# A change to a kernel

A Trainium2 kernel in raw Bass. Each change is traced through the code before it is run; then its result is given, and at the end why.

## The inputs

From the reference program:

~~~python
kernel_name = 'mk_conv_preact_d2_conv_nchw128_r2_985831'
~~~

The reference program's inputs, by name, type and shape:

~~~text
x: float32 [16, 64, 64, 64]
L0_conv_w_in: float32 [128, 64]
L0_conv_b_in: float32 [128]
L0_conv_kg_w1: float32 [128, 128]
L0_conv_kg_b1: float32 [128]
L0_conv_kg_w2: float32 [1152, 128]
L0_conv_kg_b2: float32 [1152]
L0_conv_w_out: float32 [64, 128]
L0_conv_b_out: float32 [64]
L1_conv_w_off: float32 [18, 64, 3, 3]
L1_conv_b_off: float32 [18]
L1_conv_w_mask: float32 [9, 64, 3, 3]
L1_conv_b_mask: float32 [9]
L1_conv_w_def: float32 [64, 64, 3, 3]
L1_conv_w_1x1: float32 [64, 91, 1, 1]
L1_conv_b_1x1: float32 [64]
L1_conv_bn_gamma: float32 [64]
L1_conv_bn_beta: float32 [64]
L1_conv_bn_mean: float32 [64]
L1_conv_bn_var: float32 [64]
~~~

## The kernel

This version passes the check below. Parts that the changes do not touch are left out, as marked.

~~~python
from contextlib import ExitStack
import concourse.bass as bass
from concourse import mybir
F32 = mybir.dt.float32
I32 = mybir.dt.int32
ALU = mybir.AluOpType
ACT = mybir.ActivationFunctionType
B, C, H, W = 16, 64, 64, 64
HID = 2 * C
PIX = H * W
KK = 9
CH = 512
NCH = PIX // CH
ROWS = CH // W
TILES = CH // 128
NT = PIX // 128
PW = W + 2
TR = H + 1
REC = 2 * C
OM = 41
MROW = 32
EPS = 1e-5
PE_TAPS = 6
CONV_STEPS = KK - PE_TAPS
KERNEL_STEPS = 7 + PE_TAPS
PAIRS = KK // 2
GROUPS = PAIRS + 1
COPIES = GROUPS + 1
# ... lines 29 to 39 stand in the diff
)
def is_first(n):
    return isinstance(n, int) and n == 0
def group(b, g, plan, sample, steps):
    done = 0
    for units, step in plan:
        if units > done:
            sample(b, g, done, units)
            done = units
        name, _, number = step.partition(" ")
        if name in steps:
            steps[name](b, g, int(number or 0))
    if done < KK:
        sample(b, g, done, KK)
# ... lines 54 to 60 stand in the diff
    x = ins["x"].rearrange("b c h w -> b c (h w)")
    y = out.rearrange("b c h w -> b c (h w)")
    with ExitStack() as ctx:
        def sb(name, shape, dt=F32):
            return ctx.enter_context(nc.sbuf_tensor(name, shape, dt))
        def ps(name):
            return ctx.enter_context(nc.psum_tensor(name, [128, CH], F32))
        def sem(name):
            return ctx.enter_context(nc.semaphore(name))
        ident = sb("ident", [128, 128])
        pair2 = sb("pair2", [128, 128])
        grid = sb("grid", [128, NT, 2 * KK])
        base = sb("base", [128, B])
# ... lines 74 to 77 left out
        w_om = sb("w_om", [128, 6, OM])
        w_1x1a = sb("w_1x1a", [C, C])
        w_last = sb("w_last", [C + OM, C])
# ... lines 81 to 87 left out
        half_bom = sb("half_bom", [OM, 1])
# ... lines 89 to 98 left out
        xb = sb("xb", [128, 2, PIX])
        xh = sb("xh", [128, PW, PW])
        n0_z = sb("n0_z", [128, 2, CH])
        n0, zs, th = n0_z, n0_z[0:C, 0, :], n0_z[0:C, 1, :]
        mr0 = sb("mr0", [128, 2])
        kb = sb("kb", [128, KK])
        diag = sb("diag", [128, PE_TAPS, 128])
        uc = sb("uc", [128, 2, CH])
        stat1 = sb("stat1", [128, NCH, 6])
        aggr1 = sb("aggr1", [128, 2])
        gmean1 = sb("gmean1", [128, 1])
        dev1 = sb("dev1", [128, 1])
        sq1 = sb("sq1", [128, 1])
# ... lines 112 to 121 stand in the diff
        fl = sb("fl", [128, NT, 2 * KK])
        w0 = sb("w0", [128, NT, 2 * KK])
        ti = sb("ti", [128, NT, 2 * KK], I32)
        cat = sb("cat", [128, 2, PIX])
        idx = sb("idx", [128, 2 * NCH, KK, TILES], I32)
        wgt = sb("wgt", [128, 2 * NCH, KK, TILES, 4])
        w_def = wgt[:, :, :, :, :].rearrange("p g k t d -> p (g k t d)")[0:C, 0:KK * C]
        ixu = sb("ixu", [128, 2, KK, TILES], I32)
        gat = sb("gat", [128, KK, TILES * 2 * REC])
        pairs = sb("pairs", [128, PAIRS, TILES, 2 * C])
        single = sb("single", [128, TILES // 2, 2 * C])
        val = sb("val", [128, 2, CH])
        oc = sb("oc", [C, CH])
        mish = [uc, gat[:, 1, :].rearrange("p (j c) -> p j c", j=2)]
        tap_ps = [ps("tap_ps0"), ps("tap_ps1")]
        z_ps = ps("z_ps")
        xh_ps = ps("xh_ps")
        yo_ps = ps("yo_ps")
        tr_ps = ps("tr_ps")
        om_ps = ps("om_ps")
        wgt_ps = ps("wgt_ps")
# ... lines 143 to 149 stand in the diff
        x_in = [sem("x_in_lower"), sem("x_in_upper")]
        x_stat_done, kernel_dve, kernel_pe, kernel_act = sem("x_stat_done"), sem("kernel_dve"), sem("kernel_pe"), sem("kernel_act")
        n0_done, xh_mm, xh_done = sem("n0_done"), sem("xh_mm"), sem("xh_done")
        conv, taps_mm = sem("conv"), sem("taps_mm")
        clip, mished = sem("clip"), sem("mished")
        exp_done, ln_done, tanh_done = sem("exp_done"), sem("ln_done"), sem("tanh_done")
# ... lines 156 to 164 stand in the diff
        ixu_done = sem("ixu_done")
        gathered = [sem(f"gathered{k}") for k in range(KK)]
        wgt_done = sem("wgt_done")
        scaled, summed, tap_mm, tap_done, z_mm = sem("scaled"), sem("summed"), sem("tap_mm"), sem("tap_done"), sem("z_mm")
        zs_done, th_done, mul_done, oc_done, oc_out = (sem("zs_done"), sem("th_done"), sem("mul_done"),
                                                       sem("oc_done"), sem("oc_out"))
        tick = {"pe": tick_pe, "act": tick_act, "dve": tick_dve, "pool": tick_pool}
        def held(eng, who, s, v):
            eng.wait_ge(s, v)
            eng.sem_inc(tick[who], 1)
        WEIGHTS = {
            "ident": ident[:, :], "pair2": pair2[:, :],
            "grid": grid[:, :, :], "base": base[:, :], "w_in": w_in[:, :], "w_out": w_out[:, :],
            "kg_w1": kg_w1[:, :], "kg_w2": kg_w2[:, :, :], "w_om": w_om[:, :, :], "w_def": w_def,
            "w_1x1a": w_1x1a[:, :], "w_cat": w_last[C:C + OM, :], "vec": vec[:, :], "b_1x1": b_1x1[:, :],
# ... lines 180 to 183 left out
        b_om, gamma, beta = vec[0:OM, 3:4], vec[0:C, 4:5], vec[0:C, 5:6]
        bn_mean, bn_var = vec[0:C, 6:7], vec[0:C, 7:8]
        def span(c):
            return bass.ds(c * CH, CH)
        def steps_ps(n):
            return z_ps if isinstance(n, int) and n == 1 else xh_ps
        def pairs_back(n):
            return 1 if is_first(n) else 0
        def inner(buf, lo, hi, r0, c0):
            return buf[lo:hi, bass.ds(r0, ROWS), c0:c0 + W]
# ... lines 194 to 201 stand in the diff
                if not is_first(n):
                    sp.wait_ge(x_in[h], n * 16)
# ... lines 204 to 217 stand in the diff
                sp.dma_start(dst, oc[:, :]).then_inc(oc_out, 16)
            load_x(0, 1)
# ... lines 220 to 230 stand in the diff
            with sp.Fori(0, NCH // 2) as s:
                store_chunks(0, s)
            def image(b, more, load):
                if load:
                    sp.wait_ge(np_done, b * 2 + 2)
                    load_x(b + 2, 1)
                with sp.Fori(0, 4) as g:
# ... lines 238 to 247 left out
                    store_chunks(b + 1, 3)
                store_out(b, 6)
                store_out(b, NCH - 1)
                if load:
                    load_x(b + 2, 0)
            with sp.Fori(0, B - 2) as b:
                image(b, True, True)
# ... lines 255 to 272 stand in the diff
                        q = b * NCH + two * 2 + i
                        held(pool, "pool", ixu_done, q + 1)
                        for k in range(KK):
                            held(pool, "pool", summed, q * KK + (k + 1))
                            for t in range(TILES):
                                pool.indirect_dma_start(gat[:, k, t * 2 * REC:(t + 1) * 2 * REC], None, table_rows,
                                                        bass.IndirectOffsetOnAxis(ixu[:, i, k, t:t + 1], 0)).then_inc(gathered[k], 16)
            with pool.Fori(0, B) as b:
                image(b)
        @block.tensor
        def _(pe):
            pe.sem_inc(xh_mm, 2)
            pe.sem_inc(yo_mm, 2)
            pe.sem_inc(tr_mm, 2)
            pe.sem_inc(px_mm, 2)
            pe.sem_inc(tap_mm, GROUPS)
            pe.sem_inc(z_mm, 2)
            pe.wait_ge(weights_in, ALL_WEIGHTS)
            def x_mean(n):
                pe.wait_ge(kernel_dve, n * KERNEL_STEPS + 1)
                pe.matmul(steps_ps(n)[:, MEAN:MEAN + 1], pair2[C:, :], aggr0[C:, 0:1], start=True, stop=True).then_inc(kernel_pe, 1)
            def x_var(n):
                pe.wait_ge(kernel_dve, n * KERNEL_STEPS + 4)
                pe.matmul(steps_ps(n)[:, VAR:VAR + 1], pair2[C:, :], sq0[C:, :], start=True, stop=True).then_inc(kernel_pe, 1)
            def x_norm(n):
                pe.wait_ge(kernel_dve, n * KERNEL_STEPS + 6)
                pe.matmul(steps_ps(n)[:, POOL:POOL + 1], w_in[C:, :], dev0[C:, :], start=True, stop=True).then_inc(kernel_pe, 1)
            def hidden_units(n):
# ... lines 301 to 307 left out
            def hidden(n, s):
                held(pe, "pe", x1_done, n * NCH + 1)
                held(pe, "pe", rec_done, n * NCH + 1)
                held(pe, "pe", om_act, n * NCH + 2)
                held(pe, "pe", px_done, n * NCH + 1)
                for j in range(2):
# ... lines 314 to 316 left out
                    pe.matmul((xh_ps, yo_ps)[j][:, :], w_in[C:, :], n0[C:, j, :], start=True, stop=True).then_inc(xh_mm, 1)
            def taps(n, s, j, buf=0):
                held(pe, "pe", xh_done, n * NCH + (NCH + 2))
                held(pe, "pe", kernel_dve, n * KERNEL_STEPS + KERNEL_STEPS)
                if not is_first(n) or s > 1:
                    held(pe, "pe", mished, n * NCH + s * 2 + (j - 1) - 2 * pairs_back(n))
                for k in range(PE_TAPS):
                    m = pe.matmul(conv_ps[buf][j][:, :], diag[:, k, :], inner(xh, 0, 128, (s * 2 + j) * ROWS + k // 3, k % 3),
                                  start=(k == 0), stop=(k == PE_TAPS - 1))
                m.then_inc(taps_mm, 1)
            def project(n, s, buf=0):
                for j in range(2):
                    q = n * NCH + s * 2 + j
                    pe.wait_ge(mished, q + 1)
                    pe.wait_ge(x1_done, n * NCH + s * 2 + 1)
                    pe.matmul((xh_ps, yo_ps)[j][:, :], w_out[:, :], mish[buf][:, j, :], start=True, stop=True).then_inc(yo_mm, 1)
            def group_mean(n):
                pe.wait_ge(gn_dve, n * GN_STEPS + 1)
                pe.matmul(xh_ps[:, 0:1], pair2[:, :], aggr1[:, 0:1], start=True, stop=True).then_inc(gn_pe, 1)
            def group_var(n):
# ... lines 337 to 358 stand in the diff
                for t in range(2 * TILES):
                    m = pe.transpose(xh_ps[:, t * OM:(t + 1) * OM], omc[:, t // TILES, t % TILES * 128:(t % TILES + 1) * 128], ident[0:OM, 0:OM])
                m.then_inc(px_mm, 2)
            def transposes(q, p):
                pe.wait_ge(summed, q * KK + (KK + min(2 * p + 2, KK)))
                pe.wait_ge(tap_done, q * COPIES + (2 if p == 0 else p + 1))
                for t in range(TILES if p < PAIRS else TILES // 2):
                    m = pe.transpose(tap_ps[p % 2][:, t * 128:(t + 1) * 128], pairs[:, p, t, :] if p < PAIRS else single[:, t, :], ident[:, :])
                m.then_inc(tap_mm, 1)
            def product(b, g, p):
# ... lines 369 to 371 left out
                if p == PAIRS:
                    held(pe, "pe", cat_done, (b + 1) * NCH)
# ... lines 374 to 376 left out
                else:
                    pe.matmul(z_ps[0:C, :], w_last[:, :], cat[0:C + OM, b % 2, span(g)], start=False, stop=True).then_inc(z_mm, 1)
            def sample(b, g, lo=0, hi=KK):
                q = b * NCH + g
                for k in range(lo, hi):
# ... lines 382 to 386 left out
                        transposes(q, PAIRS)
                        product(b, g, PAIRS - 1)
                        product(b, g, PAIRS)
            x_mean(0)
            x_var(0)
            x_norm(0)
            hidden_units(0)
# ... lines 394 to 421 stand in the diff
                    x_var(1)
                if s == 2:
                    x_norm(1)
                    hidden_units(1)
                    kernels(1)
            def image(b, more, further):
                steps = {"taps": lambda b, g, i: taps(b + 1, g, i), "project": lambda b, g, i: project(b + 1, g),
                         "group_mean": lambda b, g, i: group_mean(b + 1), "group_var": lambda b, g, i: group_var(b + 1),
                         "last_row": lambda b, g, i: last_row(b + 1), "to_table": lambda b, g, i: to_table(b + 1, i),
                         "offsets": lambda b, g, i: offsets(b + 1, i, i % 2), "to_pixels": lambda b, g, i: to_pixels(b + 1, i)} if more else {}
                if further:
                    steps["hidden"] = lambda b, g, i: hidden(b + 2, i)
                    steps["x_mean"] = lambda b, g, i: x_mean(b + 2)
                    steps["x_var"] = lambda b, g, i: x_var(b + 2)
                    steps["x_norm"] = lambda b, g, i: x_norm(b + 2)
                    steps["hidden_units"] = lambda b, g, i: hidden_units(b + 2)
# ... lines 438 to 447 left out
            with pe.Fori(0, B - 2) as b:
                image(b, True, True)
            image(B - 2, True, False)
            image(B - 1, False, False)
        @block.scalar
        def _(act):
            act.sem_inc(xh_done, 2)
            act.sem_inc(px_done, 1)
            act.sem_inc(tap_done, 2)
            act.sem_inc(zs_done, 1)
            act.sem_inc(rec_done, 1)
            act.sem_inc(om_act, 2)
# ... lines 460 to 462 left out
            def x_var(n):
                act.wait_ge(kernel_pe, n * 5 + 2)
                act.activation(std0[:, :], steps_ps(n)[:, VAR:VAR + 1], ACT.Sqrt, bias=eps_c[:, :]).then_inc(kernel_act, 1)
            def x_norm(n):
                act.wait_ge(kernel_pe, n * 5 + 3)
                act.activation(pooled[:, :], steps_ps(n)[:, POOL:POOL + 1], ACT.Identity, bias=b_in).then_inc(kernel_act, 1)
            def hidden_units(n):
                act.wait_ge(kernel_pe, n * 5 + 4)
                act.activation(hcx[:, :], steps_ps(n)[:, UNITS:UNITS + 1], ACT.Relu, bias=kg_b1).then_inc(kernel_act, 1)
            def hidden(n, s):
                held(act, "act", conv, n * (NCH * CONV_STEPS) + 1)
                for j in range(2):
                    held(act, "act", xh_mm, n * NCH + s * 2 + (j + 3))
                    act.activation(inner(xh, 0, 128, (s * 2 + j) * ROWS + 1, 1), (xh_ps, yo_ps)[j][:, :].rearrange("p (r w) -> p r w", r=ROWS),
# ... lines 477 to 486 left out
                    act.activation(u[:, j, :], u[:, j, :], ACT.Ln, bias=one_c[:, :]).then_inc(ln_done, 1)
            def tanh(n, s, buf=0):
                u = mish[buf]
                for j in range(2):
                    act.wait_ge(ln_done, n * NCH + s * 2 + (j + 1))
                    act.activation(u[:, j, :], u[:, j, :], ACT.Tanh).then_inc(tanh_done, 1)
            def group_var(n):
# ... lines 494 to 511 stand in the diff
                bank = (om_ps, yo_ps)[j]
                act.wait_ge(om_mm, q + 1)
                act.wait_ge(px_mm, q + 1)
                if not is_first(n) or c > 1:
                    act.wait_ge(cat_done, q - j)
                act.activation(omc[0:MROW, j, :], bank[0:MROW, :], ACT.Identity, bias=b_om[0:MROW, :])
                act.activation(omc[MROW:OM, j, :], bank[MROW:OM, :], ACT.Tanh, bias=half_bom[MROW:OM, :], scale=0.5).then_inc(om_act, 1)
                act.wait_ge(om_act, q + 3)
# ... lines 520 to 530 stand in the diff
                    held(act, "act", math, (b + indices) * MATH_STEPS)
                    held(act, "act", gathered[KK - 1], q * (16 * TILES))
                    act.activation(ixu[:, bass.ds((q + 1) % 2, 1), :, :].rearrange("p o k t -> p (o k t)"),
                                   idx[:, bass.ds((q + 1) % (2 * NCH), 1), :, :].rearrange("p o k t -> p (o k t)"), ACT.Copy).then_inc(ixu_done, 1)
                for k in range(lo, hi):
                    if k % 2 == 0 and k > 0:
                        p = k // 2 - 1
                        act.wait_ge(tap_mm, q * GROUPS + (GROUPS + p + 1))
                        act.wait_ge(z_mm, q * GROUPS + (p + 1))
                        act.activation(val[:, p % 2, :], tap_ps[p % 2][:, :], ACT.Copy).then_inc(tap_done, 1)
                    if k == KK - 1:
                        act.wait_ge(tap_mm, q * GROUPS + 2 * GROUPS)
                        for h in range(2):
                            act.activation(cat[0:C, b % 2, span(g)].rearrange("p (t h x) -> p t h x", h=2, x=128)[:, :, h, :],
                                           tap_ps[PAIRS % 2][C * h:C * h + C, 0:CH // 2].rearrange("p (t x) -> p t x", x=128), ACT.Copy).then_inc(tap_done, 1)
                if hi < KK:
                    return
                act.wait_ge(z_mm, q * GROUPS + (GROUPS + 2))
# ... lines 549 to 552 left out
            def sample_last(b, g, lo, hi):
                sample(b, g, lo, hi, 2)
            def sample_end(b, g, lo, hi):
                sample(b, g, lo, hi, 0)
            x_var(0)
            x_norm(0)
            hidden_units(0)
            act.wait_ge(cleared, 2)
            for s in range(NCH // 2):
                hidden(0, s)
            for s in range(NCH // 2):
                exp(0, s, s % 2)
                ln(0, s, s % 2)
                tanh(0, s, s % 2)
# ... lines 567 to 586 stand in the diff
                    x_norm(1)
                    hidden_units(1)
# ... lines 589 to 595 stand in the diff
                    steps["x_var"] = lambda b, g, i: x_var(b + 2)
                    steps["x_norm"] = lambda b, g, i: x_norm(b + 2)
                    steps["hidden_units"] = lambda b, g, i: hidden_units(b + 2)
                group(b, 0, PLAN_FIRST, sample, steps)
                with act.Fori(1, 4) as g:
                    group(b, g, PLAN_BLOCK0, sample, steps)
                group(b, 4, PLAN_NORM, sample, steps)
                for i in range(3):
# ... lines 604 to 606 left out
            with act.Fori(0, B - 2) as b:
                image(b, True, True)
            image(B - 2, True, False)
            image(B - 1, False, False)
        @block.vector
        def _(dve):
            dve.sem_inc(x1_done, 1)
            dve.sem_inc(oc_done, 1)
            dve.sem_inc(conv, 1)
            dve.sem_inc(n0_done, 1)
            dve.sem_inc(summed, KK)
# ... lines 618 to 626 left out
            def x_stats(n, s):
                held(dve, "dve", x_in[1], n * 16 + 16)
                for j in range(2):
                    dve.bn_stats(stat0[C:, bass.ds(s * 2 + j, 1), :].rearrange("p o s -> p (o s)"), xb[C:, n % 2, span(s * 2 + j)]).then_inc(x_stat_done, 1)
            def x_mean(n):
                held(dve, "dve", x_stat_done, n * NCH + NCH)
                dve.bn_aggr(aggr0[C:, :], stat0[C:, :, :].rearrange("p c s -> p (c s)")).then_inc(kernel_dve, 1)
            def x_var(n):
# ... lines 635 to 640 left out
            def x_norm(n):
# ... lines 642 to 646 left out
            def kernels(n):
# ... lines 648 to 651 left out
                for k in range(PE_TAPS):
                    dve.tensor_scalar(diag[:, k, :], ident[:, :], kb[:, k:k + 1], None, ALU.mult).then_inc(kernel_dve, 1)
            def convolve(n, s, row, buf=0):
                if row == PE_TAPS // 3:
                    held(dve, "dve", xh_done, n * NCH + (NCH + 2))
                q0 = n * NCH + s * 2
                for k in range(3 * row, 3 * row + 3):
                    for j in range(2):
                        acc = conv_ps[buf][j][:, :].rearrange("p (r w) -> p r w", r=ROWS)
                        src = inner(xh, 0, 128, (s * 2 + j) * ROWS + k // 3, k % 3)
                        if k == PE_TAPS:
                            dve.wait_ge(taps_mm, q0 + (j + 1))
                        else:
                            dve.wait_ge(conv, q0 * CONV_STEPS + (2 * (k - PE_TAPS) + j))
                        dve.scalar_tensor_tensor(acc, src, kb[:, k:k + 1], acc, ALU.mult, ALU.add).then_inc(conv, 1)
                if row < 2:
                    return
                for j in range(2):
                    if not is_first(n):
                        dve.wait_ge(yo_mm, q0 + (j + 1))
                    elif s > 1:
                        dve.wait_ge(yo_mm, q0 + (j - 1))
                    dve.wait_ge(conv, q0 * CONV_STEPS + (2 * CONV_STEPS + j))
                    dve.tensor_scalar(mish[buf][:, j, :], conv_ps[buf][j][:, :], 20.0, None, ALU.min).then_inc(clip, 1)
            def project(n, s, buf=0):
                for j in range(2):
                    dve.wait_ge(tanh_done, n * NCH + s * 2 + (j + 1))
                    dve.tensor_tensor(mish[buf][:, j, :], mish[buf][:, j, :], conv_ps[buf][j][:, :], ALU.mult).then_inc(mished, 1)
            def residual(n, s):
                held(dve, "dve", x_in[0], n * 16 + 16)
                for j in range(2):
                    q = n * NCH + s * 2 + j
                    own = xb[:, n % 2, span(s * 2 + j)]
                    held(dve, "dve", yo_mm, q + 3)
                    dve.scalar_tensor_tensor(own, (xh_ps, yo_ps)[j][:, :], b_out, own, ALU.add, ALU.add).then_inc(x1_done, 1)
                    held(dve, "dve", x1_done, q + 2)
                    dve.bn_stats(stat1[:, bass.ds(s * 2 + j, 1), :].rearrange("p o s -> p (o s)"), own).then_inc(st_done, 1)
            def group_mean(n):
                held(dve, "dve", st_done, n * NCH + NCH)
                dve.bn_aggr(aggr1[:, :], stat1[:, :, :].rearrange("p c s -> p (c s)")).then_inc(gn_dve, 1)
            def group_var(n):
                dve.wait_ge(gn_pe, n * 2 + 1)
                dve.tensor_copy(gmean1[:, :], xh_ps[:, 0:1]).then_inc(gn_dve, 1)
                dve.tensor_tensor(dev1[:, :], aggr1[:, 0:1], xh_ps[:, 0:1], ALU.subtract).then_inc(gn_dve, 1)
                dve.wait_ge(gn_dve, n * GN_STEPS + 3)
                dve.scalar_tensor_tensor(sq1[:, :], dev1[:, :], dev1[:, :], aggr1[:, 1:2], ALU.mult, ALU.add).then_inc(gn_dve, 1)
            def normalise(n, half):
                if half == 0:
                    dve.wait_ge(gn_act, n + 1)
                    dve.reciprocal(rstd1[:, :], std1[:, :]).then_inc(gn_dve, 1)
                    held(dve, "dve", gn_dve, n * GN_STEPS + 5)
                lo, r0 = half * C, 1 - half
                dve.tensor_scalar(np1[lo:lo + C, r0:r0 + H, 1:1 + W],
                                  xb[lo:lo + C, n % 2, :].rearrange("p (r w) -> p r w", r=H),
                                  gmean1[lo:lo + C, :], rstd1[lo:lo + C, :], ALU.subtract, ALU.mult).then_inc(np_done, 1)
            def points_of(n, part, counter, before, g0, groups):
# ... lines 708 to 710 left out
                slots = bass.ds((n % 2) * NCH + g0, groups)
                tiles = bass.ds(g0 * TILES, groups * TILES)
                if part == 0:
                    held(dve, "dve", px_done, n * NCH + (g0 + groups + 1))
                    then(1, dve.tensor_tensor(pt[:, tiles, :], px[:, tiles, 0:2 * KK], grid[:, tiles, :], ALU.add))
                    then(2, dve.tensor_scalar(pt[:, tiles, :], pt[:, tiles, :], -1.0, float(H), ALU.max, ALU.min))
# ... lines 717 to 720 left out
                if part == 1:
                    then(7, dve.tensor_scalar(fl[:, tiles, :], fl[:, tiles, :], float(H - 1), None, ALU.min))
                    then(8, dve.tensor_tensor(pt[:, tiles, :], pt[:, tiles, :], fl[:, tiles, :], ALU.subtract))
                    then(9, dve.tensor_scalar(w0[:, tiles, :], pt[:, tiles, :], -1.0, 1.0, ALU.mult, ALU.add))
                    then(10, dve.scalar_tensor_tensor(fl[:, tiles, 0:KK], fl[:, tiles, 0:KK], float(PW), fl[:, tiles, KK:2 * KK], ALU.mult, ALU.add))
                    then(11, dve.tensor_scalar(idx[:, slots, :, :].rearrange("p g k t -> p g t k"),
                                               fl[:, tiles, 0:KK].rearrange("p (g t) k -> p g t k", g=groups),
                                               base[:, bass.ds(n, 1)], None, ALU.add))
                if part == 2:
                    then(12, dve.tensor_tensor(w0[:, tiles, 0:KK], w0[:, tiles, 0:KK], px[:, tiles, MROW:OM], ALU.mult))
                    then(13, dve.tensor_tensor(pt[:, tiles, 0:KK], pt[:, tiles, 0:KK], px[:, tiles, MROW:OM], ALU.mult))
# ... lines 732 to 737 left out
            def points(n, part):
                points_of(n, part, math, n * MATH_STEPS, 0, NCH)
            def first_points(s, part):
                points_of(0, part, first_math, s * MATH_STEPS, 2 * s, 2)
            def add_corners(q, k):
                p, half = k // 2, k % 2
                if half == 0:
                    held(dve, "dve", tap_mm, q * GROUPS + (p + 1))
                total = pairs[:, p, :, half * C:half * C + C] if p < PAIRS else single[:, :, :].rearrange("p t (h c) -> p (t h) c", h=2)
# ... lines 747 to 749 left out
            def sample(b, g, lo=0, hi=KK):
                q = b * NCH + g
                if lo == 0:
                    held(dve, "dve", math, b * MATH_STEPS + MATH_STEPS)
                    held(dve, "dve", scaled, q * KK)
                    dve.tensor_copy(wgt_ps[:, 0:KK * TILES * 4], wgt[:, bass.ds(q % (2 * NCH), 1), :, :, :].rearrange("p o k t d -> p (o k t d)")).then_inc(wgt_done, 1)
                    held(dve, "dve", wgt_done, q + 1)
                for k in range(lo, hi):
# ... lines 758 to 765 left out
            def finish(b, g):
# ... lines 767 to 770 left out
                held(dve, "dve", oc_out, q * 16 + 16)
                dve.scalar_tensor_tensor(oc[:, :], th[:, :], 0.5, xb[0:C, b % 2, span(g)], ALU.mult, ALU.add).then_inc(oc_done, 1)
            for s in range(NCH // 2):
                x_stats(0, s)
            x_mean(0)
            x_var(0)
            x_norm(0)
# ... lines 778 to 796 stand in the diff
                step[0] += 1
                inst.then_inc(chain, 1)
                dve.wait_ge(chain, step[0])
            dve.wait_ge(weights_in, ALL_WEIGHTS)
            dve.wait_ge(set_pe, 1)
            then(dve.tensor_copy(w_pair[:, :, :].rearrange("p k c -> p (k c)"), tap_ps[0][:, 0:PAIRS * C]))
            then(dve.tensor_copy(w_last[0:C, :], tap_ps[0][0:C, PAIRS * C:GROUPS * C]))
            dve.sem_inc(set_dve, 1)
            dve.wait_ge(set_act, 1)
            then(dve.reciprocal(bn_scale[:, :], bn_tmp[:, :]))
            then(dve.tensor_tensor(bn_scale[:, :], bn_scale[:, :], gamma, ALU.mult))
            then(dve.tensor_tensor(bn_shift[:, :], b_1x1[:, :], bn_mean, ALU.subtract))
            then(dve.tensor_tensor(bn_shift[:, :], bn_shift[:, :], bn_scale[:, :], ALU.mult))
# ... lines 810 to 815 stand in the diff
            for part in range(3):
                first_points(0, part)
            x_var(1)
            for part in range(3):
                first_points(1, part)
            x_norm(1)
            for part in range(3):
# ... lines 823 to 828 left out
            dve.sem_inc(math, MATH_STEPS)
            def image(b, more, further):
                steps = {"convolve": lambda b, g, i: convolve(b + 1, g, i),
                         "project": lambda b, g, i: project(b + 1, g),
                         "residual": lambda b, g, i: residual(b + 1, g), "group_mean": lambda b, g, i: group_mean(b + 1),
                         "group_var": lambda b, g, i: group_var(b + 1), "normalise": lambda b, g, i: normalise(b + 1, i),
                         "points": lambda b, g, i: points(b + 1, i)} if more else {}
                if further:
                    steps["hidden"] = lambda b, g, i: hidden(b + 2, i)
                    steps["x_stats"] = lambda b, g, i: x_stats(b + 2, g)
                    steps["x_mean"] = lambda b, g, i: x_mean(b + 2)
                    steps["x_var"] = lambda b, g, i: x_var(b + 2)
                    steps["x_norm"] = lambda b, g, i: x_norm(b + 2)
                    steps["kernels"] = lambda b, g, i: kernels(b + 2)
                steps["finish"] = lambda b, g, i: finish(b, g - 1)
# ... lines 844 to 849 left out
                finish(b, NCH - 1)
            with dve.Fori(0, B - 2) as b:
                image(b, True, True)
            image(B - 2, True, False)
            image(B - 1, False, False)
def kernel(**inputs):
# ... lines 856 to 862 left out
    arrays["ident"] = np.eye(128, dtype=np.float32)
# ... lines 864 to 866 left out
    grid = np.zeros((128, NT, 2 * KK), np.float32)
    grid[:, :, 0:KK] = (2 * t[None, :, None] + p[:, None, None] // W - 1) + k[None, None, :] // 3
    grid[:, :, KK:] = (p[:, None, None] % W - 1) + k[None, None, :] % 3
    arrays["grid"] = grid
    arrays["base"] = np.tile((np.arange(B) % 2 * (TR * PW) + PW + 1).astype(np.float32), (128, 1))
# ... lines 872 to 877 left out
    w_om = np.zeros((2, C, 2, 3, OM), np.float32)
    for ky in range(3):
        w_om[ky % 2, :, ky // 2, :, 0:KK] = w_off[0::2, :, ky, :].transpose(1, 2, 0)
        w_om[ky % 2, :, ky // 2, :, KK:2 * KK] = w_off[1::2, :, ky, :].transpose(1, 2, 0)
        w_om[ky % 2, :, ky // 2, :, MROW:OM] = w_mask[:, :, ky, :].transpose(1, 2, 0)
    arrays["w_om"] = w_om.reshape(128, 6, OM)
    arrays["w_def"] = np.ascontiguousarray(get("L1_conv_w_def").reshape(C, C, KK).transpose(0, 2, 1)).reshape(C, KK * C)
    w_1x1 = get("L1_conv_w_1x1")[:, :, 0, 0]
    arrays["w_1x1a"] = np.ascontiguousarray(w_1x1[:, 0:C].T)
    w_cat = np.zeros((OM, C), np.float32)
    w_cat[0:KK] = w_1x1[:, C:C + 2 * KK:2].T
    w_cat[KK:2 * KK] = w_1x1[:, C + 1:C + 2 * KK:2].T
    w_cat[MROW:OM] = w_1x1[:, C + 2 * KK:].T
    arrays["w_cat"] = w_cat
    vec = np.zeros((128, 8), np.float32)
# ... lines 893 to 897 left out
    vec[MROW:OM, 3] = get("L1_conv_b_mask")
# ... lines 899 to 903 left out
    ins = {n: nc.dram_tensor("in_" + n, a.shape, mybir.dt.from_np(a.dtype), kind="ExternalInput").ap()
           for n, a in arrays.items()}
    out = nc.dram_tensor("out_0", (B, C, H, W), F32, kind="ExternalOutput").ap()
# ... lines 907 to 909 left out
~~~

## The check

Each version is built for the chip and then run in the instruction-level simulator with its race detector on. The run must end, and the outputs must be finite and agree with the reference within bounds. A version can fail by a data race, a semaphore race, a deadlock, NaN or inf, wrong values, a read of memory that it has not written, or a refusal by the build. The simulator fills memory that was never written with NaN and refuses most reads of bytes that still belong to an earlier tile.

## Change 1, to the kernel above

~~~diff
--- before.py
+++ after.py
@@ -29,11 +29,11 @@
 PLAN_FIRST = ((1, "taps 0"), (2, "taps 1"), (3, "convolve 2"), (4, "exp"), (5, "ln"), (6, "tanh"), (7, "x_stats"), (8, "project"), (KK, "residual"))
 PLAN_BLOCK0 = ((1, "finish"),) + PLAN_FIRST
 PLAN_NORM = ((1, "finish"), (1, "group_mean"), (2, "group_var"), (3, "normalise 0"), (4, "normalise 1"),
-             (4, "x_mean"), (5, "last_row"), (5, "stage 0"), (5, "x_var"), (6, "to_table 0"), (6, "x_norm"), (7, "offsets 0"), (7, "to_table 1"), (7, "hidden_units"),
+             (4, "x_mean"), (5, "last_row"), (5, "x_var"), (6, "to_table 0"), (6, "x_norm"), (7, "offsets 0"), (7, "to_table 1"), (7, "hidden_units"),
              (8, "kernels"), (8, "offsets 1"))
 PLAN_PREPARE = (
-    ((1, "to_pixels 0"), (1, "stage 1"), (2, "finish"), (2, "to_table 2"), (3, "offsets 2"), (3, "to_table 3"), (4, "offsets 3"),
-     (5, "to_pixels 1"), (5, "stage 2"), (6, "to_table 4"), (7, "offsets 4"), (7, "to_table 5"), (8, "offsets 5"), (KK, "to_pixels 2"), (KK, "stage 3")),
+    ((1, "to_pixels 0"), (2, "finish"), (2, "to_table 2"), (3, "offsets 2"), (3, "to_table 3"), (4, "offsets 3"),
+     (5, "to_pixels 1"), (6, "to_table 4"), (7, "offsets 4"), (7, "to_table 5"), (8, "offsets 5"), (KK, "to_pixels 2")),
     ((1, "to_table 6"), (2, "finish"), (2, "offsets 6"), (2, "to_table 7"), (3, "offsets 7"), (4, "to_pixels 3"),
      (6, "points 0"), (7, "points 1"), (8, "points 2")),
     ((1, "finish"), (3, "hidden 0"), (4, "hidden 1"), (5, "hidden 2"), (6, "hidden 3")),
@@ -54,7 +54,9 @@
 GN_STEPS = 5
 MEAN, VAR, POOL, UNITS, KERN = 400, 401, 402, 403, 404
 MATH_STEPS = 17
-REC_SLOT = 32 * NCH // 2
+IDX_STEP = 11
+REC_SLOT = 16 * NCH // 2
+LAST = (TR * PW - PIX) // 2
 def build(nc, ins, out):
     table = nc.dram_tensor("patch_table", (2 * TR, PW, REC), F32).ap()
     table_rows = table.rearrange("r x d -> (r x) d")
@@ -112,10 +114,9 @@
         std1 = sb("std1", [128, 1])
         rstd1 = sb("rstd1", [128, 1])
         np1 = sb("np1", [128, PW, PW])
-        stg = uc
+        np_runs = np1[:, :, :].rearrange("p r x -> p (r x)")
         rec = sb("rec", [128, 2, TILES, REC])
-        stg_l = sb("stg_l", [128, W])
-        rec_l = sb("rec_l", [W, REC])
+        rec_l = sb("rec_l", [LAST, 2 * REC])
         omc = sb("omc", [OM, 2, CH])
         px = sb("px", [128, NT, OM])
         pt = sb("pt", [128, NT, 2 * KK])
@@ -143,7 +144,6 @@
         conv_ps = [(tr_ps, om_ps), (z_ps, wgt_ps)]
         weights_in = sem("weights_in")
         cleared, consts_set = sem("cleared"), sem("consts_set")
-        border_out = sem("border_out")
         set_chain = sem("set_chain")
         set_dve, set_pe, set_act = sem("set_dve"), sem("set_pe"), sem("set_act")
         tick_pe, tick_act, tick_dve, tick_pool = sem("tick_pe"), sem("tick_act"), sem("tick_dve"), sem("tick_pool")
@@ -156,9 +156,9 @@
         yo_mm, x1_done, st_done = sem("yo_mm"), sem("x1_done"), sem("st_done")
         gn_dve, gn_pe, gn_act = sem("gn_dve"), sem("gn_pe"), sem("gn_act")
         np_done = sem("np_done")
-        stg_done, tr_mm, rec_done = sem("stg_done"), sem("tr_mm"), sem("rec_done")
+        tr_mm, rec_done = sem("tr_mm"), sem("rec_done")
         rec_out = [sem("rec_out0"), sem("rec_out1")]
-        last_stg, last_mm, last_rec, last_out = sem("last_stg"), sem("last_mm"), sem("last_rec"), sem("last_out")
+        last_mm, last_rec, last_out = sem("last_mm"), sem("last_rec"), sem("last_out")
         om_mm, om_act, om_done, cat_done = sem("om_mm"), sem("om_act"), sem("om_done"), sem("cat_done")
         px_mm, px_done = sem("px_mm"), sem("px_done")
         math, first_math = sem("math"), sem("first_math")
@@ -194,8 +194,8 @@
         block = ctx.enter_context(nc.Block())
         @block.sync
         def _(sp):
-            sp.sem_inc(rec_out[0], 32)
-            sp.sem_inc(rec_out[1], 32)
+            sp.sem_inc(rec_out[0], 16)
+            sp.sem_inc(rec_out[1], 16)
             sp.sem_inc(last_out, 16)
             sp.sem_inc(oc_out, 16)
             def load_x(n, h):
@@ -204,14 +204,14 @@
                 sp.dma_start(xb[C * h:C * h + C, n % 2, :], x[n, :, :] if isinstance(n, int) else x[bass.ds(n, 1), :, :].rearrange("o c p -> (o c) p")).then_inc(x_in[h], 16)
             def store_last(n):
                 sp.wait_ge(last_rec, n + 1)
-                sp.dma_start(table[bass.ds((n % 2) * TR + H, 1), 1:1 + W, :].rearrange("o x d -> (o x) d"), rec_l[:, :]).then_inc(last_out, 16)
+                dst = table_rows[bass.ds((n % 2) * (TR * PW) + PIX, 2 * LAST), :].rearrange("(t p) d -> p t d", p=LAST)
+                sp.dma_start(dst, rec_l[:, :].rearrange("p (t d) -> p t d", t=2)).then_inc(last_out, 16)
             def store_chunks(n, s):
                 for j in range(2):
                     c = s * 2 + j
                     sp.wait_ge(rec_done, n * NCH + s * 2 + (j + 2))
-                    for r in range(2):
-                        dst = table[bass.ds((n % 2) * TR + c * ROWS, ROWS), 1:1 + W, :].rearrange("(t r) x d -> r x t d", r=2)[r]
-                        sp.dma_start(dst, rec[64 * r:64 * r + 64, j, :, :]).then_inc(rec_out[j], 16)
+                    dst = table_rows[bass.ds((n % 2) * (TR * PW) + c * CH, CH), :].rearrange("(t p) d -> p t d", p=128)
+                    sp.dma_start(dst, rec[:, j, :, :]).then_inc(rec_out[j], 16)
             def store_out(b, g):
                 sp.wait_ge(oc_done, b * NCH + g + 2)
                 dst = y[b, :, span(g)] if isinstance(b, int) else y[bass.ds(b, 1), :, span(g)].rearrange("o c p -> (o c) p")
@@ -220,11 +220,6 @@
             for name, tile in WEIGHTS.items():
                 sp.dma_start(tile, ins[name]).then_inc(weights_in, 16)
             load_x(0, 0)
-            sp.wait_ge(cleared, 2)
-            zero_runs = table_rows.rearrange("(a p n) d -> a p (n d)", a=3, p=110)
-            zeros = np1[:, :, :].rearrange("p a b -> p (a b)")[0:110, 0:zero_runs.shape[2]]
-            for a in range(3):
-                sp.dma_start(zero_runs[a], zeros).then_inc(border_out, 16)
             for h in (1, 0):
                 load_x(1, h)
             store_last(0)
@@ -255,18 +250,16 @@
             image(B - 2, True, False)
             image(B - 1, False, False)
             sp.wait_ge(oc_out, 16 * (B * NCH + 1))
-            sp.wait_ge(rec_out[0], B * REC_SLOT + 32)
-            sp.wait_ge(rec_out[1], B * REC_SLOT + 32)
+            sp.wait_ge(rec_out[0], B * REC_SLOT + 16)
+            sp.wait_ge(rec_out[1], B * REC_SLOT + 16)
             sp.wait_ge(last_out, 16 * (B + 1))
-            sp.wait_ge(border_out, 48)
         @block.gpsimd
         def _(pool):
             pool.memset(xh[:, :, :], 0.0).then_inc(cleared, 1)
             pool.memset(np1[:, :, :], 0.0).then_inc(cleared, 1)
-            pool.wait_ge(border_out, 48)
             def image(b):
-                held(pool, "pool", rec_out[0], b * REC_SLOT + (REC_SLOT + 32))
-                held(pool, "pool", rec_out[1], b * REC_SLOT + (REC_SLOT + 32))
+                held(pool, "pool", rec_out[0], b * REC_SLOT + (REC_SLOT + 16))
+                held(pool, "pool", rec_out[1], b * REC_SLOT + (REC_SLOT + 16))
                 held(pool, "pool", last_out, b * 16 + 32)
                 with pool.Fori(0, NCH // 2) as two:
                     for i in range(2):
@@ -337,22 +330,26 @@
                 pe.wait_ge(gn_dve, n * GN_STEPS + 4)
                 pe.matmul(xh_ps[:, 1:2], pair2[:, :], sq1[:, :], start=True, stop=True).then_inc(gn_pe, 1)
             def last_row(n):
-                held(pe, "pe", last_stg, n + 1)
-                pe.transpose(xh_ps[0:W, 128:128 + REC], stg_l[:, :], ident[:, :]).then_inc(last_mm, 1)
+                held(pe, "pe", np_done, n * 2 + 2)
+                for t in range(2):
+                    m = pe.transpose(xh_ps[0:LAST, (t + 1) * REC:(t + 2) * REC], np_runs[:, PIX + t * LAST:PIX + (t + 1) * LAST], ident[:, :])
+                m.then_inc(last_mm, 1)
                 held(pe, "pe", last_rec, n + 1)
             def to_table(n, c):
                 q = n * NCH + c
-                pe.wait_ge(stg_done, q + 1)
+                pe.wait_ge(np_done, n * 2 + 2)
                 pe.wait_ge(rec_done, q + 1)
                 for t in range(TILES):
-                    m = pe.transpose(tr_ps[:, t * 128:(t + 1) * 128], stg[:, c % 2, t * 128:(t + 1) * 128], ident[:, :])
+                    m = pe.transpose(tr_ps[:, t * 128:(t + 1) * 128], np_runs[:, c * CH + t * 128:c * CH + (t + 1) * 128], ident[:, :])
                 m.then_inc(tr_mm, 1)
-            def offsets(n, c, j):
-                held(pe, "pe", om_act, n * NCH + c + 1)
-                for i in range(6):
+            def offsets(n, c, j, lo=0, hi=6):
+                if lo == 0:
+                    held(pe, "pe", om_act, n * NCH + c + 1)
+                for i in range(lo, hi):
                     m = pe.matmul((om_ps, yo_ps)[j][0:OM, :], w_om[:, i, :], inner(np1, 0, 128, c * ROWS + 2 * (i // 3), i % 3),
                                   start=(i == 0), stop=(i == 5))
-                m.then_inc(om_mm, 1)
+                if hi == 6:
+                    m.then_inc(om_mm, 1)
             def to_pixels(n, s):
                 held(pe, "pe", om_done, n * NCH + s * 2 + 2)
                 held(pe, "pe", px_done, n * NCH + s * 2 + 1)
@@ -394,28 +391,33 @@
             kernels(0)
             for s in range(NCH // 2):
                 hidden(0, s)
-            for s in range(NCH // 2 + 2):
-                if s < NCH // 2:
-                    for j in range(2):
-                        taps(0, s, j, s % 2)
-                if s > 1:
-                    project(0, s - 2, s % 2)
-                if s == 1:
-                    for p in range(GROUPS):
-                        c0, c1 = 2 * p * C, min(2 * p + 2, KK) * C
-                        m = pe.matmul(tap_ps[0][0:c1 - c0, p * C:(p + 1) * C], w_def[:, c0:c1], w_1x1a[:, :], start=True, stop=True)
-                    m.then_inc(set_pe, 1)
+            for s in range(NCH // 2):
+                for j in range(2):
+                    taps(0, s, j, s % 2)
+                if s > 0:
+                    project(0, s - 1, (s - 1) % 2)
+            for p in range(GROUPS):
+                c0, c1 = 2 * p * C, min(2 * p + 2, KK) * C
+                m = pe.matmul(tap_ps[0][0:c1 - c0, p * C:(p + 1) * C], w_def[:, c0:c1], w_1x1a[:, :], start=True, stop=True)
+            m.then_inc(set_pe, 1)
+            project(0, NCH // 2 - 1, 1)
             group_mean(0)
             group_var(0)
             last_row(0)
             to_table(0, 0)
-            to_table(0, 1)
-            for s in range(NCH // 2):
-                for j in range(2):
-                    offsets(0, s * 2 + j, j)
-                    if s < NCH // 2 - 1:
-                        to_table(0, s * 2 + (j + 2))
-                to_pixels(0, s)
+            for c in range(2):
+                offsets(0, c, c, 0, 3)
+                to_table(0, c * 2 + 1)
+                offsets(0, c, c, 3, 6)
+                to_table(0, c * 2 + 2)
+            to_pixels(0, 0)
+            for c in range(5, NCH):
+                to_table(0, c)
+            for s in range(NCH // 2):
+                if s > 0:
+                    for j in range(2):
+                        offsets(0, s * 2 + j, j)
+                    to_pixels(0, s)
                 if s == 0:
                     x_mean(1)
                 if s == 1:
@@ -494,18 +496,12 @@
                 act.wait_ge(gn_pe, n * 2 + 2)
                 act.activation(std1[:, :], xh_ps[:, 1:2], ACT.Sqrt, bias=eps_c[:, :]).then_inc(gn_act, 1)
             def last_row(n):
-                act.wait_ge(np_done, n * 2 + 2)
-                act.activation(stg_l[:, :], np1[:, H, 1:1 + W], ACT.Copy).then_inc(last_stg, 1)
                 act.wait_ge(last_mm, n + 1)
                 act.wait_ge(last_out, n * 16 + 16)
-                act.activation(rec_l[:, :], xh_ps[0:W, 128:128 + REC], ACT.Copy).then_inc(last_rec, 1)
-            def stage(n, s):
-                for j in range(2):
-                    held(act, "act", tr_mm, n * NCH + s * 2 + (j + 1))
-                    act.activation(stg[:, j, :].rearrange("p (r w) -> p r w", r=ROWS), inner(np1, 0, 128, (s * 2 + j) * ROWS, 1), ACT.Copy).then_inc(stg_done, 1)
+                act.activation(rec_l[:, :], xh_ps[0:LAST, REC:3 * REC], ACT.Copy).then_inc(last_rec, 1)
             def to_table(n, c):
                 act.wait_ge(tr_mm, n * NCH + (c + 3))
-                act.wait_ge(rec_out[c % 2], (n * (NCH // 2) + c // 2) * 32 + 32)
+                act.wait_ge(rec_out[c % 2], (n * (NCH // 2) + c // 2) * 16 + 16)
                 act.activation(rec[:, c % 2, :, :].rearrange("p t d -> p (t d)"), tr_ps[:, :], ACT.Copy).then_inc(rec_done, 1)
             def offsets(n, c, j):
                 q = n * NCH + c
@@ -520,11 +516,11 @@
                 act.activation(omc[MROW:OM, j, :], omc[MROW:OM, j, :], ACT.Identity, bias=half_c[MROW:OM, :], scale=0.5).then_inc(om_done, 1)
             def to_pixels(n, s):
                 q0 = n * NCH + s * 2
-                held(act, "act", om_done, q0 + 2)
-                act.activation(cat[C:C + OM, n % 2, bass.ds(s * (2 * CH), 2 * CH)], omc[:, :, :].rearrange("p j c -> p (j c)"), ACT.Copy).then_inc(cat_done, 2)
                 held(act, "act", px_mm, q0 + 4)
                 act.activation(px[:, bass.ds(s * (2 * TILES), 2 * TILES), :],
                                xh_ps[:, 0:2 * TILES * OM].rearrange("p (t o) -> p t o", o=OM), ACT.Copy).then_inc(px_done, 2)
+                held(act, "act", om_done, q0 + 2)
+                act.activation(cat[C:C + OM, n % 2, bass.ds(s * (2 * CH), 2 * CH)], omc[:, :, :].rearrange("p j c -> p (j c)"), ACT.Copy).then_inc(cat_done, 2)
             def sample(b, g, lo=0, hi=KK, indices=1):
                 q = b * NCH + g
                 if indices and lo == 0:
@@ -567,20 +563,20 @@
             group_var(0)
             last_row(0)
             act.wait_ge(set_dve, 2)
-            stage(0, 0)
             to_table(0, 0)
-            to_table(0, 1)
-            for s in range(NCH // 2):
-                if s < NCH // 2 - 1:
-                    stage(0, s + 1)
+            for c in range(2):
+                to_table(0, c * 2 + 1)
+                offsets(0, c, c)
+                to_table(0, c * 2 + 2)
+            to_pixels(0, 0)
+            for c in range(5, NCH):
+                to_table(0, c)
+            act.wait_ge(first_math, IDX_STEP)
+            act.activation(ixu[:, 0, :, :], idx[:, 0, :, :], ACT.Copy).then_inc(ixu_done, 1)
+            for s in range(1, NCH // 2):
                 for j in range(2):
                     offsets(0, s * 2 + j, j)
-                    if s < NCH // 2 - 1:
-                        to_table(0, s * 2 + (j + 2))
                 to_pixels(0, s)
-                if s == 1:
-                    act.wait_ge(first_math, MATH_STEPS)
-                    act.activation(ixu[:, 0, :, :], idx[:, 0, :, :], ACT.Copy).then_inc(ixu_done, 1)
                 if s == 1:
                     x_var(1)
                 if s == 2:
@@ -589,7 +585,7 @@
             def image(b, more, further):
                 steps = {"exp": lambda b, g, i: exp(b + 1, g), "ln": lambda b, g, i: ln(b + 1, g), "tanh": lambda b, g, i: tanh(b + 1, g),
                          "group_var": lambda b, g, i: group_var(b + 1), "last_row": lambda b, g, i: last_row(b + 1),
-                         "stage": lambda b, g, i: stage(b + 1, i), "to_table": lambda b, g, i: to_table(b + 1, i),
+                         "to_table": lambda b, g, i: to_table(b + 1, i),
                          "offsets": lambda b, g, i: offsets(b + 1, i, i % 2), "to_pixels": lambda b, g, i: to_pixels(b + 1, i)} if more else {}
                 if further:
                     steps["hidden"] = lambda b, g, i: hidden(b + 2, i)
@@ -778,19 +774,13 @@
             kernels(0)
             for s in range(NCH // 2):
                 hidden(0, s)
-            for s in range(NCH // 2 + 1):
-                if s > 1:
-                    residual(0, s - 2)
-                if s < NCH // 2:
-                    convolve(0, s, 2, s % 2)
+            for s in range(NCH // 2):
                 if s > 0:
                     project(0, s - 1, (s - 1) % 2)
-            residual(0, NCH // 2 - 1)
-            dve.wait_ge(border_out, 48)
-            group_mean(0)
-            group_var(0)
-            for half in range(2):
-                normalise(0, half)
+                convolve(0, s, 2, s % 2)
+                if s > 0:
+                    residual(0, s - 1)
+            project(0, NCH // 2 - 1, 1)
             step = [0]
             chain = set_chain
             def then(inst):
@@ -810,6 +800,12 @@
             then(dve.tensor_tensor(bn_shift[:, :], bn_shift[:, :], beta, ALU.add))
             then(dve.tensor_scalar(half_bom[:, :], b_om, 0.5, None, ALU.mult))
             dve.sem_inc(set_dve, 1)
+            residual(0, NCH // 2 - 1)
+            dve.wait_ge(cleared, 2)
+            group_mean(0)
+            group_var(0)
+            for half in range(2):
+                normalise(0, half)
             for s in range(NCH // 2):
                 x_stats(1, s)
             x_mean(1)
~~~

### Trace

1. Hunks in order.
 - Plans: every `stage` step goes.
 - Constants: `IDX_STEP = 11`, `REC_SLOT = 16 * NCH // 2`, `LAST`.
 - SBUF: `stg` and `stg_l` go; `np_runs` is a flat view of `np1`; `rec_l` becomes [97, 256].
 - Semaphores: `border_out`, `stg_done`, `last_stg` go.
 - SP: `rec_out` seeds of 16, flat stores into `table_rows`, no zero fill.
 - Pool: no border wait, new `rec_out` thresholds.
 - PE: `last_row` and `to_table` read `np_runs` after `np_done`; `offsets` can be split; the preamble is reordered.
 - ACT: `last_row`, `to_table`, `to_pixels` and the preamble change, and `ixu` waits for step 11.
 - DVE: the preamble is reordered, and `cleared` replaces `border_out`.

2. Shapes. TR*PW = 65*66 = 4290, PIX = 4096, so LAST = 97 and 4096 + 2*97 = 4290. `np_runs` has 66*66 = 4356 columns; the last transpose reads 4193..4290, in bounds. Its output is `xh_ps[0:97, 256:384]`. `ident` covers 128 input partitions.

3. Does the table keep its layout? Old: table[row, 1+w] = np1[row, 1+w], with zero borders. New: table row r*66+x = np1[r, x]. Chunk c, tile t, pixel p goes through `tr_ps[p, t*128+d]` and `rec[p, j, t, d]` to row c*512 + t*128 + p, which "(t p) d -> p t d" with p=128 names. The tail does the same with p=97. The border values come from `pool.memset(np1[:, :, :], 0.0)`, since `normalise` writes only columns 1:65 and rows 1:65 or 0:64. Identical contents.

4. Is an unwritten table byte gathered now that the zero fill is gone? 8*512 + 194 = 4290 rows per slot are stored. The largest index is 63*66 + 63 + 67 = 4288, and the record after it is 4289, the slot's last. The smallest is -66 - 1 + 67 = 0. Both slots are complete before use, by the next counts.

5. `rec_out[j]`: seed 16, four stores of 16 per image. Pool at b=0 waits for 80 = 16 + 64; at b=15, 15*64 + 80 = 1040 = 16 + 16*64. ACT chunk 0 waits 16, chunk 2 waits 32 (store 0 landed), image 1 chunk 0 waits 80. A second store on one semaphore is issued only after `rec_done` from an ACT copy that waited for the first, so one is in flight. The DMA page in the Trainium skill warns about two DMAs sharing a count; that does not arise. `last_out` is unchanged.

6. Borders of `np1`: is the memset ordered before the PE reads? `dve.wait_ge(cleared, 2)` precedes `normalise`, and PE waits `held(pe, "pe", np_done, n * 2 + 2)`. Ordered transitively, and the DVE write into `np1` too.

7. The other direction: can `normalise(n+1)` overwrite `np1` under a transpose of image n? `tr_mm` is awaited by ACT `to_table`, ACT then raises `px_done`, and DVE `points` waits on it; `last_mm` feeds ACT likewise. Closed before the next `normalise`.

8. PE/DVE convolution preamble. DVE: convolve 0; project 0, convolve 1, residual 0; project 1, convolve 2, residual 1; project 2, convolve 3, residual 2; project 3. PE: taps 0; taps 1, project 0; taps 2, project 1; taps 3, project 2; set matmuls; project 3.
 taps(0,2) waits `mished` 1 and 2, from DVE project 0. Convolve 2 waits `yo_mm` 3 and 4, from seed 2 plus PE project 0. PE project 1 waits `x1_done` 3 = seed 1 plus residual 0; residual 0 waits `yo_mm` 3 and 4. Convolve 3 waits `yo_mm` 5 and 6, from PE project 1. PE project 3 waits `x1_done` 7 (residual 2) and `mished` 7, 8. No cycle.

9. Set-up block: DVE waits `set_pe`, which PE raises before project 3 and without DVE's residual 3. It also waits `set_act`; that increment is not printed. The scalar block from `x_var(0)` to `group_var(0)` is wholly printed and lacks it, so among printed gaps it most plausibly sits at lines 460 to 462, ahead of everything. Then `set_dve` reaches 2 before `group_mean`, and ACT's wait for 2 is met. The position stays unverified.

10. Table preamble. PE: tt0, off0 (0–2), tt1, off0 (3–5), tt2, off1a, tt3, off1b, tt4, pixels 0, tt5–7. ACT: tt0, tt1, off0, tt2, tt3, off1, tt4, pixels 0, tt5–7. PE tt2 needs `rec_done` 3, from ACT tt1; PE tt3 needs 4, from ACT tt2, which needs `rec_out[0]` 32, from SP after `store_last(0)`. ACT off1 needs `px_mm` 2, the seed. PE pixels 0 needs `om_done` 2, from off1. All advance.

11. Does a transpose inside an open accumulation break it? The group lives in `om_ps` or `yo_ps`, the transposes write `tr_ps`. The PSUM page confines a `first_mm` clear to the output's bank, so partial sums survive; `om_mm` fires only when `hi == 6`.

12. ACT then waits `first_math` 11. DVE's part 0 needs `px_done` 3 = seed 1 + 2, already raised by `to_pixels(0, 0)`. Step 11 is the `idx` write of slots 0 and 1, and later steps do not touch it. The body of `then` is left out; its step numbers indicate one count per instruction. PE's x_mean(1) needs DVE x_mean(1), issued before `first_points`. Later, PE x_var(1) follows DVE x_var(1). No loop.

13. Early gathers: `gat[:, 1, :]` is `mish[1]`. Pool waits `rec_out` 80, hence chunk 7, hence PE work after project 3. Ordered.

14. `xh_ps` columns: the last row now takes 128..384, group values 0..1, steps from 400 on. Disjoint bytes. DVE `x_var` may read column 400 near PE's `last_row` write in that bank; that pairing lacked an ordering edge in the old plan also, and its DVE lines are left out, so it cannot be closed fully. `held(pe, "pe", last_rec, n + 1)` keeps `to_pixels` off the tail.

15. `tr_ps` reuse by taps(1): PE passes `om_done` 4, from ACT offsets behind tt7. `omc` reuse after the `to_pixels` swap still waits `cat_done` and `px_mm`.

16. Space: `rec_l` grows 512 bytes per partition, `stg_l` frees 256, net +256. The printed tiles already come near 200 KiB and several sizes are left out, so the total cannot be formed; a small residual risk of refusal.

17. Weighing. Layout, counts, orderings and preamble schedule close. The riskiest new access is PE reading `np1` borders directly, closed by `dve.wait_ge(cleared, 2)` ahead of `np_done`. Remaining doubts are the bank pairing, the unseen `set_act` and the space. The forecast is a pass.

Verdict before the run: it passes the check (chance of passing: 82 in 100).

### Result

The version failed with a data race.

~~~text
PsumBankConflict: PSUM bank conflict (core 0): PE WRITE(xh_ps) and the earlier DVE READ(xh_ps) both use PSUM bank 3, partitions 64-95, and nothing orders them: the earlier instruction is DVE instruction #368 and engine PE is only synchronized with DVE instructions through #366.
Prior Instruction I-5790 : DVE TensorTensor out=[dt.float32@dev0_set+64:[[1, 64], [1, 1]]] in=[dt.float32@aggr0_set+128:[[2, 64], [1, 1]], dt.float32@xh_ps_set+33168:[[512, 64], [1, 1]]] op=AluOpType.subtract  update:S[kernel_dve]++1
Current Instruction I-1568 :  PE Matmult out=[dt.float32@xh_ps_set+128:[[512, 97], [1, 128]]] in=[dt.float32@ident_set:[[128, 128], [1, 128]], dt.float32@np1_set+4096:[[4356, 128], [1, 97]]] start_tensor_calc=True stop_tensor_calc=True is_transpose=True tile_size=(128, 128) tile_position=(0, 0) 
~~~

## Trying a fix

Step 14 names the pair but misses the widened partitions. The DVE read at 33168 = 64*512 + 400 is `MEAN` on partitions 64 up, in `x_var`. The PE write at column 128 is `last_row`'s first transpose. It used to cover `xh_ps[0:W, ...]`, partitions 0-63; with `LAST` = 97 it enters the read's quadrants. In `PLAN_NORM`, PE runs `x_mean`, then `last_row`, whose `np_done` comes from DVE work before that read. Instruction #366 likely belongs to the sampling unit that DVE runs between its `x_mean` and its `x_var`. ACT's copy of `xh_ps[0:LAST, ...]` is equally unordered against the read. A repair by ordering must order both accesses against it. Putting `x_mean` after `last_row` does so in one line: PE holds for `last_rec` before the `kernel_pe` increment. A `kernel_dve` wait would need a case for images without further kernels.

~~~diff
--- before.py
+++ after.py
@@ -30,5 +30,5 @@
 PLAN_BLOCK0 = ((1, "finish"),) + PLAN_FIRST
 PLAN_NORM = ((1, "finish"), (1, "group_mean"), (2, "group_var"), (3, "normalise 0"), (4, "normalise 1"),
-             (4, "x_mean"), (5, "last_row"), (5, "x_var"), (6, "to_table 0"), (6, "x_norm"), (7, "offsets 0"), (7, "to_table 1"), (7, "hidden_units"),
+             (5, "last_row"), (5, "x_mean"), (5, "x_var"), (6, "to_table 0"), (6, "x_norm"), (7, "offsets 0"), (7, "to_table 1"), (7, "hidden_units"),
              (8, "kernels"), (8, "offsets 1"))
 PLAN_PREPARE = (
~~~

The mean matmul now follows `last_rec`, so DVE's read follows both the transposes and ACT's copy. Earlier group reads precede `np_done`. The preamble's `x_mean(1)` uses `z_ps`, so it is untouched. No count or space changes. The new risk is a wait cycle, since DVE's `x_var` now depends on ACT's `last_row`; ACT reaches that at the same unit as before, needing only earlier sampling. Left-out sampling lines and a possibly hidden second fault keep some doubt. Chance of passing: 79 in 100.

The patched version passed the check.

The run confirms that the swap removes the report and brings no deadlock in the check; the patched version was not run on a chip. The patch cures the fault. It gives up the mean step's place ahead of sampling unit 4. The forecast's "needing only earlier sampling" is too narrow: ACT `last_row` also waits for `last_mm` and `last_out`. Placing #366 in that sampling unit is likely, not shown: DVE's `x_var` lines are left out.

## Why change 1 failed

The deciding rule is in the Trainium skill's page on PSUM, and the message agrees: two engines may not use one bank and quadrant together, even at different columns. Before the change, the transpose ended at partition 63 and DVE's reads of the mean began at 64, so separate quadrants protected the pair without any wait. PE's first wait for those DVE reads is `kernel_dve` +4 in its own `x_var`, after `last_row`. On a chip an overlap raises `PSUM_COLLISION` and mostly corrupts the read; not run.

The trace in hindsight. Step 14 went wrong. It saw this pair, then set it aside: "that pairing lacked an ordering edge in the old plan also". That is true of the order, but it compared columns ("Disjoint bytes") and never partitions, so it took a missing edge that was harmless before for one that stays harmless.

The printed code had the answer. `aggr0[C:, ...]` and `dev0[C:, :]` put DVE's side of the mean chain on partitions 64–127, and step 2 had already written `xh_ps[0:97, 256:384]`. That step checked bounds and `ident`, not which quadrants were entered.

PE `last_row` has one wait ahead of its transposes, on `np_done`, so the missing edge was visible too. Step 17 listed the bank pairing as a mere doubt and ranked the `np1` borders as the riskiest access. The patched version leaves those borders and the `cleared` wait as they were, and it passed.

To carry over. When a change widens a PSUM output's partition range, list the 32-partition quadrants it newly enters. For each other engine using that bank there, find the wait that orders the two; disjoint columns do not help.
